# A change to a kernel

A Trainium2 kernel in raw Bass. Each change is traced through the code before it is run; then its result is given, and at the end why.

## The kernel

This version passes the check below. Parts that the changes do not touch are left out, as marked.

~~~python
import math
import concourse.bass as bass
from concourse import mybir
from contextlib import ExitStack
class Chain:
    def __init__(self, engine, done):
        self.engine, self.done, self.base, self.n, self.per, self.turn = engine, done, 0, 0, 0, 0
    def enter(self, turn, per):
        if not self.per:
            self.base += self.n
        self.turn, self.per, self.n = turn, per, 0
    def leave(self, turns):
        assert self.n == self.per, (self.n, self.per)
        self.base, self.per, self.turn, self.n = self.base + turns * self.per, 0, 0, 0
    def __call__(self, instruction):
        instruction.then_inc(self.done, 1)
        self.n += 1
        self.engine.wait_ge(self.done, self.turn * self.per + (self.base + self.n))
def await_turn(engine, sem, turn, per, value):
    if isinstance(turn, int):
        if per * turn + value > 0:
            engine.wait_ge(sem, per * turn + value)
    else:
        engine.wait_ge(sem, turn * per + value)
def gnn_moe_kernel(nc, x, src, dst, edge_weight, gnn_w, gate_w, gate_b, w1, b1, w2, b2, gamma, beta, out):
    fp32, bf16, i32, u32, i16 = mybir.dt.float32, mybir.dt.bfloat16, mybir.dt.int32, mybir.dt.uint32, mybir.dt.int16
    ALU, ACT, AX = mybir.AluOpType, mybir.ActivationFunctionType, mybir.AxisListType
    ds = bass.ds
    P = 128
    N, D = x.shape
    NE = src.shape[0]
    EX, _, F = w1.shape
    EPS = 1e-5
    NB = D // P
    NW = -(-N // P)
# ... lines 36 to 38 left out
    NP = NW * P
# ... lines 40 to 44 left out
    assert P * COLS >= NE > (P - 1) * COLS
    RESTE = NE - (P - 1) * COLS
    RG = 16
    SP_ = 32
    KR = SP_ // RG
    KG = 2 * KR
    QC = P * KG
    assert 2 * P * SP_ >= P * CT + NW * (RG - 1)
    PIECES = 3
# ... lines 54 to 63 stand in the diff
    FB = F // P
    MAXT = 2 * NP // P + EX
    NWT = MAXT // 2 + 1
    CAP = NP + P
    RW = 264
    TOKEN, CHOICE = D, D + 1
    slots_dram = nc.dram_tensor("slots", [EX * CAP, RW], fp32).ap()
    y_dram = nc.dram_tensor("expert_out", [2 * NP + 5 * P, D], fp32).ap()
    xn_dram = nc.dram_tensor("xn_rows", [NP, D], fp32).ap()
    recs_dram = nc.dram_tensor("edge_groups", [GROWS + NC * QC, 2 * RG], fp32).ap()
    ctx = ExitStack()
    with ctx:
        def sb(name, shape, dt):
            return ctx.enter_context(nc.sbuf_tensor(name, shape, dt))
        def bank(name, shape, dt=fp32):
            return ctx.enter_context(nc.psum_tensor(name, shape, dt))
        def sem(name):
            return ctx.enter_context(nc.semaphore(name))
# ... lines 82 to 89 stand in the diff
        upper = sb("upper", [P, P], bf16)
        ones_b = sb("ones_b", [P, P], bf16)
        nil = sb("nil", [P, D], bf16)
        x1 = sb("x1", [P, NWT, D], fp32)
        rstd2 = sb("rstd2", [P, NWT], fp32)
        shift2 = sb("shift2", [P, NWT], fp32)
        top2 = sb("top2", [P, NW, 2], fp32)
        first_w = sb("first_w", [P, NW], fp32)
        second_w = sb("second_w", [P, NW], fp32)
        gate_sb = sb("gate_sb", [P, NB, EX], fp32)
        gate_bb = sb("gate_bb", [P, EX], fp32)
        b1_cols = sb("b1_cols", [P, EX * FB], fp32)
        gathering = ctx.enter_context(ExitStack())
        def sb(name, shape, dt):
            return gathering.enter_context(nc.sbuf_tensor(name, shape, dt))
# ... lines 105 to 112 stand in the diff
            return prepare.enter_context(nc.sbuf_tensor(name, shape, dt))
        b1_rows = sb("b1_rows", [EX * FB, P], fp32)
        w_rows = sb("w_rows", [P, NB, D], fp32)
        src_i = sb("src_i", [P, COLS], i32)
        dst_e = sb("dst_e", [P, COLS], i32)
        wgt_e = sb("wgt_e", [P, COLS], fp32)
        win_i = sb("win_i", [P, COLS], i32)
        low_i = sb("low_i", [P, COLS], i32)
# ... lines 121 to 124 left out
        assert 3 * (TT + GR) * 4 >= VALUES * COLS * 2
        pieces = tables[:].rearrange("p q e -> p (q e)")[:, 0:VALUES * COLS // 2].bitcast(bf16).rearrange("p (e v b) -> p e v b", v=VALUES, b=2)
# ... lines 127 to 138 left out
        wmask = sb("wmask", [P, NW, NC], fp32)
        gw = sb("gw", [P, NW, NC], fp32)
        iota_wi = gw[:].bitcast(i32)
        padded = iota_wi.rearrange("p w c -> p (w c)")
        gsum = sb("gsum", [P, NW], fp32)
        wsum = sb("wsum", [P, NW], fp32)
# ... lines 145 to 151 stand in the diff
        dest_i = sb("dest_i", [P, KG, NC], i32)
        slot_i, row_n = (there[:].rearrange("p (t c) -> p t c", t=CT) for there in (win_i, src_i))
        RP, RJ, RM = 3, 2, 3
        place_at = 0
        def again(*shape):
            nonlocal place_at
# ... lines 158 to 171 left out
        recs = again(NC * KG, 2 * RG).rearrange("p (c k) (f s) -> p c k f s", c=NC, f=2)
        rec_rows = again(TBLK, P // RG, 2 * RG).rearrange("p b g (f s) -> p b g f s", f=2)
# ... lines 174 to 176 left out
        code_i = again(1, TT).bitcast(i32).rearrange("p a t -> p (a t)")
# ... lines 178 to 184 left out
        xn = [sb("xn", [P, WB, D], fp32), x1[:, NW:NW + WB, :]]
        zeros = x1[:, NW + WB:NWT, :]
        ZW = GROWS // P * 2 * RG // 4
        assert ZW <= (NWT - NW - WB) * D
        bk = [bank(f"bank{i}", [P, 512]) for i in range(8)]
        sums_at = [[bk[4 + q], bk[2 + q]] for q in range(2)]
# ... lines 191 to 200 left out
        dve_own = sem("dve_own")
        dve_steps = sem("dve_steps")
        act_steps = sem("act_steps")
        pe_steps = sem("pe_steps")
        pool_steps = sem("pool_steps")
        sp_steps = sem("sp_steps")
# ... lines 207 to 240 left out
        with nc.Block() as block:
            @block.sync
            def _(sp):
                def edges(to, given, there):
                    sp.dma_start(to[0:112, :], given[0:112 * COLS].rearrange("(p e) -> p e", e=COLS)).then_inc(there, 16)
                    sp.dma_start(to[112:P - 1, :], given[112 * COLS:(P - 1) * COLS].rearrange("(p e) -> p e", e=COLS)).then_inc(there, 16)
                    sp.dma_start(to[P - 1:P, 0:RESTE], given[(P - 1) * COLS:NE].rearrange("(p e) -> p e", p=1)).then_inc(there, 16)
# ... lines 248 to 251 left out
                for t in range(WT - 1):
                    sp.dma_start(x1[:, t * WB:(t + 1) * WB, :],
# ... lines 254 to 258 left out
                sp.dma_start(x1[0:LASTW, NW - 1, :], x[(NW - 1) * P:N, :]).then_inc(x_in[WT - 1], 16)
# ... lines 260 to 281 left out
            def _(pool):
# ... lines 283 to 300 left out
                pool.memset(x1[:, NW - 1, :], 0.0).then_inc(pads_set, 1)
# ... lines 302 to 316 left out
            def _(act):
# ... lines 318 to 339 left out
                for k, (numbers, unit) in enumerate(((low_i, 1.0), (code, 256.0), (dst_e, 65536.0))):
                    act.wait_ge(code_ready, k + 1)
                    act.activation(pieces[:, :, 2 * k, :], by_two(numbers), ACT.Copy, scale=unit).then_inc(pieces_set, 1)
                act.wait_ge(wgt_in, 48)
                act.activation(pieces[:, :, 1, :], by_two(wgt_e), ACT.Copy).then_inc(pieces_set, 1)
                act.wait_ge(left_ready, 1)
                act.activation(pieces[:, :, 3, :], by_two(wgt_e), ACT.Copy).then_inc(pieces_set, 1)
                deviations(0)
                deviations(1)
                for t in range(WT):
                    if t == 3:
                        act.wait_ge(placed, 1)
                        for h, rows in enumerate((iota_f, iota_next)):
                            act.activation(iota_rows[:, h * P:(h + 1) * P, :], rows[:, :, None].to_broadcast([P, P, 2]), ACT.Copy).then_inc(rows_set, 1)
# ... lines 354 to 356 left out
                act.wait_ge(w_t, NB)
                for b in range(NB):
                    act.activation(wT[:, b, :], bk[6][:, b * D:(b + 1) * D], ACT.Copy).then_inc(wT_ready, 1)
                act.wait_ge(b1_turned, 1)
                act.activation(b1_cols[:], bk[7][:, 0:EX * FB], ACT.Copy).then_inc(b1_taken, 1)
                act.wait_ge(rec_rows_in, 16 * TBLK)
                for b in range(TBLK):
                    m = min(P, TT - b * P)
                    act.activation(by_field[0:m, b, :, :].rearrange("p f (g s) -> p f g s", s=RG),
                                   rec_rows[0:m, b, :, :, :].rearrange("p g f s -> p f g s"), ACT.Copy).then_inc(fields_parted, 1)
            @block.vector
            def _(dve):
                link = Chain(dve, dve_own)
                v = nc.vector
                def factors(t):
# ... lines 372 to 374 left out
                    v.tensor_tensor(shift[:, these], minus_mean[:, these], rstd[:, these], ALU.mult).then_inc(shift_ready, 1)
                def mark(a):
                    c0, c1 = PARTS[a]
                    n = c1 - c0
                    for t0 in range(0, CT, 14):
                        v.tensor_tensor(hot[a][:, t0:t0 + 14, :, :],
                                        win_b[:, t0:t0 + 14, None, c0:c1].to_broadcast([P, 14, NW, n]),
                                        iota_w[:, None, :, 0:n].to_broadcast([P, 14, NW, n]), ALU.is_equal).then_inc(hot_ready[a], 1)
                def starts(a):
                    c0, c1 = PARTS[a]
                    n = c1 - c0
                    before, totals = (bk[2 * a + i][:, 0:NW * n] for i in range(2))
                    pad = padded[:, 0:NW * n]
                    dve.wait_ge(totals_ready[a], 2)
                    link(v.tensor_scalar(pad, totals, float(RG - 1), None, ALU.add))
                    link(v.tensor_scalar(pad, pad, RG.bit_length() - 1, None, ALU.arith_shift_right))
                    link(v.tensor_copy(groups[:, c0:c1, :], pad.rearrange("p (w c) -> p c w", c=n)))
                    link(v.tensor_tensor_scan(gend[:, c0:c1, :].rearrange("p c w -> p (c w)"), cmask[:, c0:c1, :].rearrange("p c w -> p (c w)"),
                                              groups[:, c0:c1, :].rearrange("p c w -> p (c w)"), 0.0, ALU.mult, ALU.add))
                    v.tensor_copy(gstart[:, c0:c1, NW], gend[:, c0:c1, NW - 1])
                    link(v.tensor_tensor(gstart[:, c0:c1, 0:NW], gend[:, c0:c1, :], groups[:, c0:c1, :], ALU.subtract))
                    link(v.scalar_tensor_tensor(cum[a][:, 2 * CB - 1, :, :], gstart[:, c0:c1, 0:NW].rearrange("p c w -> p w c"), float(RG),
                                                before.rearrange("p (w c) -> p w c", c=n), ALU.mult, ALU.add))
                added = numbers = 0
                def place(a):
                    nonlocal added, numbers
# ... lines 401 to 403 left out
                    for t in range(CT):
                        if t > 0:
                            dve.wait_ge(cum_added, added + t)
# ... lines 407 to 409 left out
                        if t % CB == CB - 1:
                            dve.wait_ge(cum_added, added + t + 1)
                            these, at = slice(t + 1 - CB, t + 1), (t + 1 - CB) % (2 * CB)
                            v.tensor_tensor(h16[:, these, :, :].rearrange("p t w c -> p (t w c)"), hot[a][:, these, :, :].rearrange("p t w c -> p (t w c)"),
                                            cum[a][:, at:at + CB, :, :].rearrange("p t w c -> p (t w c)"), ALU.mult).then_inc(numbered, 1)
                    added += CT
# ... lines 416 to 424 left out
                    link(v.tensor_scalar(row, slot, SP_.bit_length() - 1, None, ALU.arith_shift_right))
# ... lines 426 to 428 left out
                def destinations():
                    for c in range(NC):
                        v.memset(delta[:, c, NW:NW + 1], float(JUNK + c * QC))
                    link(v.tensor_copy(gw[:], groups[:].rearrange("p c w -> p w c")))
                    link(v.tensor_reduce(gsum[:], gw[:], AX.X, ALU.add))
                    link(v.tensor_scalar(wsum[:], gsum[:], float(LEAST), None, ALU.max))
                    link(v.tensor_tensor_scan(wend[:], ones[:, 0:NW], wsum[:], 0.0, ALU.mult, ALU.add))
                    link(v.tensor_tensor(wstart[:], wend[:], wsum[:], ALU.subtract))
                    link(v.tensor_tensor_scan(gpos.rearrange("p w c -> p (w c)"), wmask[:].rearrange("p w c -> p (w c)"),
                                              gw[:].rearrange("p w c -> p (w c)"), 0.0, ALU.mult, ALU.add))
                    link(v.tensor_tensor(gpos, gpos, gw[:], ALU.subtract))
                    link(v.tensor_tensor(gpos, gpos, wstart[:, :, None].to_broadcast([P, NW, NC]), ALU.add))
                    link(v.tensor_tensor(delta[:, :, 0:NW], gpos.rearrange("p w c -> p c w"), gstart[:, :, 0:NW], ALU.subtract))
                    v.tensor_copy(step[:, :, 0:1], delta[:, :, 0:1])
                    link(v.tensor_tensor(step[:, :, 1:NW + 1], delta[:, :, 1:NW + 1], delta[:, :, 0:NW], ALU.subtract))
                    for k in range(KG):
                        s = v.scalar_tensor_tensor(passed[:, k, :, :].rearrange("p c w -> p (c w)"), gstart[:].rearrange("p c w -> p (c w)"),
                                                   q_f[:, k:k + 1], step.rearrange("p c w -> p (c w)"), ALU.is_le, ALU.mult)
                    link(s)
                    link(v.tensor_reduce(dest_f[:], passed, AX.X, ALU.add))
# ... lines 449 to 463 stand in the diff
                    if n >= RP:
                        dve.wait_ge(permuted, n - RP + 1)
                    v.tensor_tensor(rowhot[n % RP], iota_rows[:, None, :, :].to_broadcast([P, HB, 2 * P, 2]),
                                    row_b[:, c, ts].rearrange("p (h b) -> p h b", b=2)[:, :, None, :].to_broadcast([P, HB, 2 * P, 2]), ALU.is_equal).then_inc(rowhot_ready, 1)
                    if n >= RJ:
                        dve.wait_ge(fields_ready, n - RJ + 1)
                    v.tensor_tensor(colhot[n % RJ], iota_rows[:, None, 0:SP_, :].to_broadcast([P, HB, SP_, 2]),
                                    place_b[:, c, ts].rearrange("p (h b) -> p h b", b=2)[:, :, None, :].to_broadcast([P, HB, SP_, 2]), ALU.is_equal).then_inc(colhot_ready, 1)
                def fill(n):
# ... lines 473 to 477 left out
                    v.tensor_tensor(fields[n % RM], colhot[n % RJ][:, :, None, :, :].to_broadcast([P, HB, VALUES, SP_, 2]),
                                    pieces[:, pairs, :, None, :].to_broadcast([P, HB, VALUES, SP_, 2]),
                                    ALU.mult).then_inc(fields_ready, 1)
# ... lines 481 to 488 left out
                v.tensor_copy(iota_f[:], iota_i[:])
                v.tensor_scalar(iota_next[:], iota_i[:], float(P), None, ALU.add)
# ... lines 491 to 498 left out
                v.tensor_scalar(win_i[:], src_i[:], SH, None, ALU.arith_shift_right)
# ... lines 500 to 506 left out
                v.tensor_scalar(dst_e[:], dst_e[:], 8, None, ALU.arith_shift_right).then_inc(code_ready, 1)
                mark(1)
                dve.wait_ge(pieces_set, 4)
                v.tensor_tensor(by_two(wgt_e), by_two(wgt_e), pieces[:, :, 1, :], ALU.subtract).then_inc(left_ready, 1)
                starts(0)
                place(0)
# ... lines 513 to 515 left out
                place(1)
# ... lines 517 to 522 left out
                link(v.tensor_tensor(pieces[:, :, 5, :], by_two(wgt_e), pieces[:, :, 3, :], ALU.subtract))
# ... lines 524 to 534 left out
                v.memset(row_f[:, TT:TT + GR], 0.0)
                v.memset(wgt_f[:, TT:TT + GR], 0.0)
                v.memset(dst_i[:, TT:TT + GR], 0)
                for b in range(TBLK):
                    m = min(P, TT - b * P)
                    dve.wait_ge(recs_turned, b + 1)
                    here = slice(b * P, b * P + m)
                    v.tensor_copy(wgt_f[:, here], bk[b % 4][:, P:P + m])
                    link(v.tensor_copy(code_i[:, here], bk[b % 4][:, 0:m]))
                    dve.sem_inc(tables_ready, 1)
                    v.tensor_scalar(dst_i[:, here], code_i[:, here], SH + 1, None, ALU.arith_shift_right)
                    link(v.tensor_scalar(code_i[:, here], code_i[:, here], TWO - 1, None, ALU.bitwise_and))
                    v.tensor_copy(row_f[:, here], code_i[:, here])
            @block.tensor
            def _(pe):
                pe.wait_ge(consts, 9)
                def count(a):
                    c0, c1 = PARTS[a]
                    n = NW * (c1 - c0)
                    for t0 in range(0, CT, 14):
                        pe.wait_ge(hot_ready[a], t0 // 14 + 1)
                        for i, by in enumerate((upper, ones_b)):
                            for t in range(t0, t0 + 14):
                                s = nc.tensor.matmul(bk[2 * a + i][:, 0:n], by[:], hot[a][:, t, :, :].rearrange("p w c -> p (w c)"),
# ... lines 559 to 564 left out
                for b in range(NB):
                    for a in range(NB):
                        s = nc.tensor.transpose(bk[6][:, b * D + a * P:b * D + (a + 1) * P], w_rows[:, a, b * P:(b + 1) * P], ident[:])
                    s.then_inc(w_t, 1)
                pe.wait_ge(b1_in, 16)
                nc.tensor.transpose(bk[7][:, 0:EX * FB], b1_rows[:], ident[0:EX * FB, 0:EX * FB]).then_inc(b1_turned, 1)
# ... lines 571 to 582 left out
                for b in range(TBLK):
                    m = min(P, TT - b * P)
                    pe.wait_ge(fields_parted, b + 1)
                    if b >= 4:
                        pe.wait_ge(tables_ready, b - 3)
                    for f in range(2):
                        s = nc.tensor.transpose(bk[b % 4][:, f * P:f * P + m], by_field[0:m, b, f, :], ident[0:m, 0:m])
                    s.then_inc(recs_turned, 1)
# ... lines 591 to 614 stand in the diff
                window(w, w % 2)
            with engine.Fori(2, NW // 2) as i:
# ... lines 617 to 707 stand in the diff
                    for b in range(NB):
                        s = nc.tensor.transpose(bk[2 + q][:, b * P:(b + 1) * P], agg[q][:, b * P:(b + 1) * P], ident[:])
                    s.then_inc(agg_turned, 1)
# ... lines 711 to 738 stand in the diff
            @block.scalar
            def _(act):
                def turned(w, q):
# ... lines 742 to 747 stand in the diff
                    act.sem_inc(act_steps, 1)
# ... lines 749 to 756 stand in the diff
            with engine.Fori(0, (WT - 3) // 2) as i:
                body(i * 2 + 1, 1, 2)
                body(i * 2 + 2, 0, 2)
            body(WT - 2, 1, 1)
            body(WT - 1, 0, 0)
        def sb(name, shape, dt):
            return ctx.enter_context(nc.sbuf_tensor(name, shape, dt))
# ... lines 764 to 769 left out
        counts_i = sb("counts_i", [1, EX], i32)
        ntiles_i = sb("ntiles_i", [1, EX], i32)
        ntiles_f = sb("ntiles_f", [1, EX], fp32)
        ends_f = sb("ends_f", [1, EX], fp32)
        tiles_i = sb("expert_tiles_i", [1, EX + 1], i32)
        w1_sb = sb("w1_sb", [P, 2, NB, F], fp32)
# ... lines 776 to 782 left out
        def load_w1(engine, e, q):
            engine.dma_start(w1_sb[:, q, :, :], w1[ds(e, 1), :, :].rearrange("e (b p) f -> p (e b) f", p=P)).then_inc(w1_in[q], 16)
        def load_w2(engine, e, q):
            engine.dma_start(w2_sb[:, q, :, :], w2[ds(e, 1), :, :].rearrange("e (b p) d -> p (e b) d", p=P)).then_inc(w2_in[q], 16)
        gate_stage = ctx.enter_context(ExitStack())
        def sb(name, shape, dt):
            return gate_stage.enter_context(nc.sbuf_tensor(name, shape, dt))
# ... lines 790 to 797 left out
        xgT = sb("xgT", [P, 2, 2, NB, P], fp32)
# ... lines 799 to 807 left out
        slot_i = sb("slot_i", [P, 2, K2], i32)
# ... lines 809 to 830 left out
        def fill(engine, q):
            engine.wait_ge(counts_ready, 1)
            with engine.Fori(0, EX // 2) as i:
                e = i * 2 + q
                count = engine.value_load(counts_i[0:1, ds(e, 1)], min_val=0, max_val=NP)
                engine.dma_start(slots_dram[ds(e * CAP + count, P), :], filler[:, q, :]).then_inc(filled[q], 16)
        with nc.Block() as block:
# ... lines 838 to 849 left out
            def _(pool):
                def body(t, q, more):
                    pool.wait_ge(slots_ready, t + 1)
                    pool.wait_ge(xr_ready, t + 1)
                    pool.sem_inc(pool_steps, 1)
                    for n in range(K2):
                        pool.indirect_dma_start(slots_dram, bass.IndirectOffsetOnAxis(ap=slot_i[:, q, n:n + 1], axis=0),
                                                xr[q][:, n // 2, :], None).then_inc(sent[q], 16)
# ... lines 858 to 861 left out
            def _(act):
# ... lines 863 to 869 left out
                def rows(t, q):
                    await_turn(act, sent[q], t, 8 * K2, -8 * K2 * q)
# ... lines 872 to 875 left out
                def body(t, q, more):
                    act.wait_ge(norm2_ready, t + 1)
                    await_turn(act, xg_turned, t, NPAIR, 0)
                    act.sem_inc(act_steps, 1)
                    for j in range(WB):
                        norm(xg[:, j, :], t, j).then_inc(xg_ready, 1)
                    for g, windows in enumerate(PAIRED):
                        n = len(windows)
                        act.wait_ge(xg_turned, t * NPAIR + (g + 1))
                        await_turn(act, gated, t, NPAIR, g - 1)
                        act.activation(xgT[:, g % 2, 0:n, :, :], bk[g % 2][:, 0:n * D].rearrange("p (w b n) -> p w b n", w=n, b=NB),
                                       ACT.Copy).then_inc(xgT_ready, 1)
                    if more > 0:
                        deviations(t + 1)
                    rows(t, q)
# ... lines 891 to 897 left out
            def _(pe):
                def turn_windows(t, g):
                    pe.wait_ge(xg_ready, t * WB + (PAIRED[g][-1] + 1))
                    await_turn(pe, xgT_ready, t, NPAIR, g - 1)
# ... lines 902 to 906 left out
                def body(t, q, more):
                    await_turn(pe, logits_taken, t, 1, 0)
                    turn_windows(t, 0)
                    for g, windows in enumerate(PAIRED):
                        if g + 1 < NPAIR:
                            turn_windows(t, g + 1)
                        pe.wait_ge(xgT_ready, t * NPAIR + (g + 1))
                        for w, j in enumerate(windows):
                            for b in range(NB):
                                s = nc.tensor.matmul(bk[2][:, j * EX:(j + 1) * EX], xgT[:, g % 2, w, b, :], gate_sb[:, b, :],
                                                     start=b == 0, stop=b == NB - 1)
                        s.then_inc(gated, 1)
                    pe.wait_ge(hot_ready, t + 1)
                    nc.tensor.matmul(bk[3][:, 0:K2 * EX], upper[:], hot[:].rearrange("p n e -> p (n e)"),
                                     start=True, stop=False, skip_group_check=True)
                    for n in range(1, K2):
                        nc.tensor.matmul(bk[3][:, n * EX:K2 * EX], ones_b[:], hot[:, 0:K2 - n, :].rearrange("p n e -> p (n e)"),
                                         start=False, stop=False, skip_group_check=True)
                    nc.tensor.matmul(bk[3][:, 0:K2 * EX].rearrange("p (n e) -> p n e", e=EX), ones_b[:],
                                     carry[:, None, :].to_broadcast([P, K2, EX]),
                                     start=False, stop=True, skip_group_check=True).then_inc(ranked, 1)
                window_turns(pe, body)
                pe.wait_ge(counted, 1)
                nc.tensor.matmul(bk[0][0:1, 0:EX], ones_b[:, 0:1], carry[:], start=True, stop=True).then_inc(counted, 1)
            @block.vector
            def _(dve):
                link = Chain(dve, gate_own)
                v = nc.vector
                def measure(t):
# ... lines 936 to 938 left out
                    dve.sem_inc(dve_steps, 1)
# ... lines 940 to 948 left out
                def body(t, q, more):
# ... lines 950 to 963 left out
                    dve.sem_inc(dve_steps, 1)
# ... lines 965 to 984 left out
                    await_turn(dve, sent[q], t, 8 * K2, -8 * K2 * q)
# ... lines 986 to 1017 left out
                v.tensor_tensor(gap[:], top2[:, :, 1], top2[:, :, 0], ALU.subtract).then_inc(gap_ready, 1)
# ... lines 1019 to 1025 left out
        def sb(name, shape, dt):
            return expert_stage.enter_context(nc.sbuf_tensor(name, shape, dt))
# ... lines 1028 to 1062 left out
        with nc.Block() as block:
            @block.sync
            def _(sp):
                def tile(i, e, q, s, lo):
                    sp.wait_ge(xt_turned, s + 1)
                    sp.wait_ge(xt_read, s + 1)
                    sp.dma_start(xt[:], slots_dram[ds((e * CAP + (s - lo) * P).with_bounds(min_val=0, max_val=EX * CAP - P), P), :]).then_inc(xt_in, 16)
# ... lines 1070 to 1075 left out
                sp.sem_inc(sp_steps, 1)
# ... lines 1077 to 1084 left out
                def tile(i, e, q, s, lo):
                    pool.wait_ge(y_ready, s + 2)
                    pool.sem_inc(pool_steps, 1)
                    with pool.If((s & 1) == 0):
                        pool.indirect_dma_start(y_dram, bass.IndirectOffsetOnAxis(ap=to_i[:, 0, :], axis=0),
                                                y_sb[:, 0, :], None).then_inc(y_sent[0], 16)
                    with pool.Else():
                        pool.indirect_dma_start(y_dram, bass.IndirectOffsetOnAxis(ap=to_i[:, 1, :], axis=0),
                                                y_sb[:, 1, :], None).then_inc(y_sent[1], 16)
                    pool.nop()
# ... lines 1095 to 1099 left out
            def _(act):
                act.sem_inc(hT_ready, 1)
                def tile(i, e, q, s, lo):
                    act.wait_ge(down_done, s + 1)
                    for f in range(FB):
                        act.wait_ge(up_done, s * FB + (f + 1))
                        act.activation(hT[:, f, :], bk[f][:, 0:P], ACT.Relu,
                                       bias=b1_cols[:, ds(e * FB + f, 1)]).then_inc(hT_ready, 1)
                    act.activation(half_of(xn2, s), half_of(x1, s), ACT.Identity,
                                   bias=shift2[:, ds(s >> 1, 1)], scale=rstd2[:, ds(s >> 1, 1)]).then_inc(xn2_ready, 1)
                def end(i, e, q, hi):
# ... lines 1111 to 1120 left out
            def _(pe):
# ... lines 1122 to 1129 left out
                def start(i, e, q):
                    pe.wait_ge(w1_in[q], i * 16 + 16)
                    pe.sem_inc(pe_steps, 1)
                def tile(i, e, q, s, lo):
                    pe.wait_ge(xtT_ready, s + 1)
                    pe.wait_ge(hT_ready, s * FB + 1)
                    for f in range(FB):
                        for b in range(NB):
                            m = nc.tensor.matmul(bk[f][:, 0:P], w1_sb[:, q, b, f * P:(f + 1) * P], xtT[:, b, :],
                                                 start=b == 0, stop=b == NB - 1)
                        m.then_inc(up_done, 1)
                    pe.wait_ge(xt_in, s * 16 + 32)
                    turn_tile()
                    pe.wait_ge(y_ready, s + 1)
                    pe.wait_ge(w2_in[q], i * 16 + 16)
                    for f in range(FB):
                        pe.wait_ge(hT_ready, s * FB + (f + 2))
                        m = nc.tensor.matmul(bk[5][:, 0:D], hT[:, f, :], w2_sb[:, q, f, :], start=f == 0, stop=f == FB - 1)
                    m.then_inc(down_done, 1)
                experts(pe, start, tile, nothing)
            @block.vector
            def _(dve):
                link = Chain(dve, expert_own)
                v = nc.vector
                def take_tile():
                    v.tensor_copy(held[:], xt[:, TOKEN:CHOICE + 1]).then_inc(xt_read, 1)
                    v.tensor_copy(xtT[:], bk[4][:, 0:D].rearrange("p (b n) -> p b n", b=NB)).then_inc(xtT_ready, 1)
# ... lines 1157 to 1164 left out
                def tile(i, e, q, s, lo):
                    dve.wait_ge(xt_read, s + 2)
                    v.tensor_scalar(other[:], held[:, 1:2], iota_f[:, ds(e, 1)], float(NP), ALU.not_equal, ALU.mult).then_inc(expert_own, 1)
                    dve.wait_ge(expert_own, s * 2 + 2)
                    dve.wait_ge(y_sent[0], (s >> 1) * 16 + 16)
                    dve.wait_ge(y_sent[1], ((s + 1) >> 1) * 16 + 16)
                    v.tensor_tensor(to_i[:, ds(s & 1, 1), :].rearrange("p a b -> p (a b)"), other[:], held[:, 0:1], ALU.add).then_inc(expert_own, 1)
                    dve.wait_ge(expert_own, s * 2 + 3)
                    dve.wait_ge(xt_turned, s + 3)
                    dve.wait_ge(up_done, s * FB + FB)
                    take_tile()
                    dve.wait_ge(down_done, s + 2)
                    v.tensor_tensor(y_sb[:, ds(s & 1, 1), :].rearrange("p a d -> p (a d)"), bk[5][:, 0:D], b2_b[:, ds(e, 1), :].rearrange("p e d -> p (e d)"), ALU.add).then_inc(y_ready, 1)
                    dve.wait_ge(xn2_ready, s + 1)
                    v.tensor_tensor(half_of(x1, s), half_of(x1, s), beta_b[:, ds((s & 1) * (D // 2), D // 2)], ALU.add)
# ... lines 1180 to 1182 left out
        def sb(name, shape, dt):
            return last_stage.enter_context(nc.sbuf_tensor(name, shape, dt))
# ... lines 1185 to 1201 left out
        last_ready = sem("last_ready")
# ... lines 1203 to 1206 left out
        with nc.Block() as block:
            @block.sync
            def _(sp):
                def load(t, q):
                    for k, (to, there) in enumerate(((ya[q], ya_in[q]), (yb[q], yb_in[q]))):
                        sp.dma_start(to[:], y_dram[ds(t * (WB * P) + k * NP, WB * P), :].rearrange("(w p) d -> p w d", p=P)).then_inc(there, 16)
                def body(t, q, more):
                    if more == 2:
                        sp.wait_ge(y_summed, t + 1)
                        load(t + 2, q)
                    if more > 0:
                        for k, (w, n) in enumerate(HALVES):
                            sp.wait_ge(out_ready, t * 2 + (k + 1))
                            sp.dma_start(out[ds(t * (WB * P) + w * P, n * P), :].rearrange("(w p) d -> p w d", p=P),
                                         o[q][:, w:w + n, :]).then_inc(out_sent[q], 16)
# ... lines 1222 to 1227 left out
                sp.wait_ge(last_ready, 1)
# ... lines 1229 to 1233 left out
            def _(act):
                def body(t, q, more):
                    act.wait_ge(mv3_ready, t + 1)
                    act.activation(std3[:], mv3[:, :, 1], ACT.Sqrt, bias=eps[:]).then_inc(std3_ready, 1)
                    act.wait_ge(norm3_ready, t + 1)
                    for j in range(WB):
                        s = act.activation(o[q][:, j, :], o[q][:, j, :], ACT.Identity, bias=sh3[:, j:j + 1], scale=rs3[:, j:j + 1])
                        if j + 1 in (HALVES[1][0], WB):
                            s.then_inc(yn_ready, 1)
                window_turns(act, body)
            @block.gpsimd
            def _(pool):
                def body(t, q, more):
                    for k, (w, n) in enumerate(HALVES if more else [(0, LATE)]):
                        here = o[q][:, w:w + n, :]
                        pool.wait_ge(yn_ready, t * 2 + (k + 1))
                        pool.tensor_tensor(here, here, gamma_b[:, None, :].to_broadcast([P, n, D]), ALU.mult).then_inc(scaled, 1)
                        pool.wait_ge(scaled, t * 2 + (k + 1))
                        pool.sem_inc(pool_steps, 1)
                        pool.tensor_tensor(here, here, x1[:, ds(t * WB + w, n), :], ALU.add).then_inc(out_ready, 1)
                window_turns(pool, body)
            @block.vector
            def _(dve):
                link = Chain(dve, last_own)
                v = nc.vector
                def add_first(t, q):
                    dve.wait_ge(ya_in[q], t * 8 + (16 - 8 * q))
                    dve.sem_inc(dve_steps, 1)
# ... lines 1262 to 1265 left out
                def body(t, q, more):
# ... lines 1267 to 1271 left out
                    await_turn(dve, out_sent[q], t, 16, -16 * q)
                    dve.sem_inc(dve_steps, 1)
# ... lines 1274 to 1280 left out
                    dve.sem_inc(dve_steps, 1)
# ... lines 1282 to 1285 left out
                    await_turn(dve, yn_ready, t, 2, 0)
# ... lines 1287 to 1297 left out
                dve.sem_inc(last_ready, 1)
# ... lines 1299 to 1320 left out
~~~

## The check

Each version is built for the chip and then run in the instruction-level simulator with its race detector on. The run must end, and the outputs must be finite and agree with the reference within bounds. A version can fail by a data race, a semaphore race, a deadlock, NaN or inf, wrong values, a read of memory that it has not written, or a refusal by the build. The simulator fills memory that was never written with NaN and refuses most reads of bytes that still belong to an earlier tile. The race detector takes semaphore waits and drains, with what follows from them, as order. Queue order serves between TensorE's matmuls and transposes, except in the row-tile case below; on another engine it does not order a compute instruction's write after an earlier compute instruction's read, whatever the distance. It also counts as data races, when nothing orders them, two engines on one PSUM bank and 32-partition quadrant, reads included; two matmuls from different row tiles of one tiling mode into one bank and quadrant; and two Pool instructions in which different Q7 cores both read or both write the same 16 partitions, the cores being counted from each operand's start partition. A wait on an engine's compute instruction covers its earlier compute instructions. Most reads of SBUF or PSUM bytes last written under another tensor's name are refused, padding included.

## Change 1, to the kernel above

~~~diff
--- before.py
+++ after.py
@@ -54,10 +54,10 @@
     PARTS = [(0, 4), (4, 14)]
     TB = 14
     TWO = 2 * P
-    LEAST = 3 * P // RG
+    LEAST = 4 * P // RG
     NBATCH = CT // TB
-    GR = 16
-    TT = -(-(-(-NE // P) + 3 * NW + 1) // GR) * GR
+    GR = 32
+    TT = -(-(-(-NE // P) + 4 * NW + 1) // GR) * GR
     TBLK = -(-TT // P)
     GROWS = TT * (P // RG)
     JUNK = GROWS
@@ -82,8 +82,8 @@
         ones = sb("ones", [P, P], fp32)
         ident = sb("ident", [P, P], fp32)
         iota_i = sb("iota_i", [P, P], i32)
-        iota_f = sb("iota_f", [P, P], fp32)
-        iota_next = sb("iota_next", [P, P], fp32)
+        iota_two = sb("iota_two", [P, 2 * P], fp32)
+        iota_f, iota_next = (iota_two[:, h * P:(h + 1) * P] for h in range(2))
         part_i = sb("part_i", [P, 1], i32)
         part_f = sb("part_f", [P, 1], fp32)
         eps = sb("eps", [P, 1], fp32)
@@ -105,8 +105,7 @@
         wT = sb("wT", [P, NB, D], fp32)
         tables = sb("tables", [P, 3, TT + GR], fp32)
         dst_i, row_f, wgt_f = tables[:, 0, :].bitcast(i32), tables[:, 1, :], tables[:, 2, :]
-        first_i = sb("first_i", [1, NW + 1], i32)
-        tail_i = sb("tail_i", [1, NW], i32)
+        quad_i = sb("quad_i", [1, NW + 1], i32)
         rings_i = sb("rings_i", [1, 1], i32)
         prepare = ctx.enter_context(ExitStack())
         def sb(name, shape, dt):
@@ -145,7 +144,7 @@
         wend = sb("wend", [P, NW], fp32)
         wstart = sb("wstart", [P, NW], fp32)
         wend_i = sb("wend_i", [1, NW], i32)
-        size_i = sb("size_i", [1, NW], i32)
+        last_i = sb("last_i", [1, NW], i32)
         q_i = sb("q_i", [P, KG], i32)
         q_f = sb("q_f", [P, KG], fp32)
         dest_f = sb("dest_f", [P, KG, NC], fp32)
@@ -449,15 +448,13 @@
                     link(v.tensor_tensor(dest_f[:], dest_f[:], q_f[:, :, None].to_broadcast([P, KG, NC]), ALU.add))
                     v.tensor_copy(dest_i[:], dest_f[:]).then_inc(dest_ready, 1)
                     tile_shift = (P // RG).bit_length() - 1
-                    v.memset(first_i[:, 0:1], 0)
+                    v.memset(quad_i[:, 0:1], 1)
                     link(v.tensor_copy(wend_i[:], wend[0:1, :]))
-                    link(v.tensor_scalar(first_i[:, 1:NW + 1], wend_i[:], tile_shift, None, ALU.arith_shift_right))
-                    link(v.tensor_tensor(size_i[:], first_i[:, 1:NW + 1], first_i[:, 0:NW], ALU.subtract))
-                    link(v.tensor_scalar(size_i[:], size_i[:], 1.0, None, ALU.subtract))
-                    link(v.tensor_scalar(size_i[:], size_i[:], 1, None, ALU.arith_shift_right))
-                    v.scalar_tensor_tensor(tail_i[:], size_i[:], 2.0, first_i[:, 0:NW], ALU.mult, ALU.add)
-                    link(v.tensor_scalar(rings_i[:], first_i[:, NW:NW + 1], float(GR), None, ALU.add))
+                    link(v.tensor_scalar(last_i[:], wend_i[:], tile_shift, None, ALU.arith_shift_right))
+                    link(v.tensor_scalar(rings_i[:], last_i[:, NW - 1:NW], float(GR), None, ALU.add))
                     v.tensor_scalar(rings_i[:], rings_i[:], GR.bit_length() - 1, None, ALU.arith_shift_right)
+                    link(v.tensor_scalar(last_i[:], last_i[:], 2, None, ALU.arith_shift_right))
+                    v.tensor_scalar(quad_i[:, 1:NW + 1], last_i[:], 2.0, 1.0, ALU.mult, ALU.add)
                 def hots(n):
                     c, b = divmod(n, NBATCH)
                     ts = slice(b * TB, (b + 1) * TB)
@@ -591,24 +588,25 @@
         prepare.close()
         def sb(name, shape, dt):
             return gathering.enter_context(nc.sbuf_tensor(name, shape, dt))
-        hbuf = sb("hbuf", [P, GR, D], fp32)
+        PR = GR // 2
+        hbuf = sb("hbuf", [P, 1 + PR, 2, D], fp32)
         ix = sb("ix", [P, GR], i32)
-        picks = [sb(f"pick{q}", [P, P], fp32) for q in range(4)]
+        marks = sb("marks", [P, 2, GR], fp32)
+        picks = sb("picks", [P, 2, 2, 2 * P], fp32)
         agg = [sb(f"agg{q}", [P, D], fp32) for q in range(2)]
         aggT = [sb(f"aggT{q}", [P, NB, P], fp32) for q in range(2)]
-        gathered = [sem(f"gathered{k}") for k in range(GR)]
-        ix_in = [sem(f"ix_in{h}") for h in range(2)]
-        rows_in = sem("rows_in")
+        gathered = [sem(f"gathered{j}") for j in range(PR)]
+        ix_set = sem("ix_set")
+        marks_set = sem("marks_set")
         pick_ready = sem("pick_ready")
+        pair_in = sem("pair_in")
         used = sem("used")
-        last_ready = sem("last_pick_ready")
         closed = sem("closed")
         agg_ready = sem("agg_ready")
         agg_turned = sem("agg_turned")
         aggT_ready = sem("aggT_ready")
         projected = sem("projected")
         x1_added = sem("x1_added")
-        BIAS = 2
         HALF = GR // 2
         def window_pairs(engine, window):
             for w in range(4):
@@ -617,91 +615,71 @@
                 window(i * 2, 0)
                 window(i * 2 + 1, 1)
             window(NW - 1, 0)
-        def window_tiles(engine, w):
-            first = engine.value_load(first_i[0:1, ds(w, 1)], min_val=0, max_val=TT)
-            tail = engine.value_load(tail_i[0:1, ds(w, 1)], min_val=2, max_val=TT)
-            end = engine.value_load(first_i[0:1, ds(w + 1, 1)], min_val=3, max_val=TT)
-            return first, tail, end
+        def ring_turns(engine, body):
+            rings = engine.value_load(rings_i[0:1, 0:1], min_val=2, max_val=TT // GR)
+            body(0)
+            with engine.Fori(1, rings) as i:
+                body(i)
         with nc.Block() as block:
             @block.sync
             def _(sp):
-                def load_ix(i, h):
-                    sp.dma_start(ix[:, h * HALF:(h + 1) * HALF], dst_i[:, ds(i * GR + h * HALF, HALF)]).then_inc(ix_in[h], 16)
                 def body(i):
-                    for k in range(GR):
-                        sp.wait_ge(gathered[k], i * 16 + 16)
-                        sp.sem_inc(rows_in, 1)
-                        if k % HALF == HALF - 1:
-                            load_ix(i + 1, k // HALF)
-                rings = sp.value_load(rings_i[0:1, 0:1], min_val=2, max_val=TT // GR)
-                for h in range(2):
-                    load_ix(0, h)
-                body(0)
-                with sp.Fori(1, rings) as i:
-                    body(i)
-                for h in range(2):
-                    sp.wait_ge(ix_in[h], rings * 16 + 16)
-                sp.sem_inc(sp_steps, 1)
+                    for j in range(PR):
+                        sp.wait_ge(gathered[j], i * 32 + 32)
+                        sp.wait_ge(pick_ready, i * PR + (j + 1))
+                        sp.sem_inc(pair_in, 1)
+                ring_turns(sp, body)
             @block.gpsimd
             def _(pool):
                 def body(i):
-                    for k in range(GR):
-                        if k % HALF == 0:
-                            pool.wait_ge(ix_in[k // HALF], i * 16 + 16)
-                        await_turn(pool, used, i, GR, k + 1 + BIAS - GR)
+                    for j in range(PR):
+                        if j % (PR // 2) == 0:
+                            pool.wait_ge(ix_set, i * 2 + (j // (PR // 2) + 1))
+                        await_turn(pool, used, i, PR, j + 1 - PR)
                         pool.sem_inc(pool_steps, 1)
-                        pool.indirect_dma_start(hbuf[:, k, :], None, xn_dram,
-                                                bass.IndirectOffsetOnAxis(ap=ix[:, k:k + 1], axis=0)).then_inc(gathered[k], 16)
-                rings = pool.value_load(rings_i[0:1, 0:1], min_val=2, max_val=TT // GR)
-                body(0)
-                with pool.Fori(1, rings) as i:
-                    body(i)
+                        for k in range(2):
+                            pool.indirect_dma_start(hbuf[:, 1 + j, k, :], None, xn_dram,
+                                                    bass.IndirectOffsetOnAxis(ap=ix[:, 2 * j + k:2 * j + k + 1], axis=0)).then_inc(gathered[j], 16)
+                ring_turns(pool, body)
             @block.vector
             def _(dve):
-                link = Chain(dve, dve_own)
                 v = nc.vector
-                def pick(s, n, q):
-                    rows = (iota_f, iota_next)[q]
-                    return v.tensor_scalar(picks[n][:], rows[:], row_f[:, ds(s, 1)], wgt_f[:, ds(s, 1)], ALU.is_equal, ALU.mult)
-                def add(w):
-                    dve.wait_ge(projected, w + 1)
-                    here = x1[:, ds(w, 1), :].rearrange("p w d -> p (w d)")
-                    v.tensor_tensor(here, here, bk[4 + add.q][:, 0:D], ALU.add).then_inc(x1_added, 1)
-                def window(w, q):
-                    first, tail, end = window_tiles(dve, w)
-                    with dve.Fori(first, tail, 2) as s:
+                def number(i, h):
+                    v.tensor_copy(ix[:, h * HALF:(h + 1) * HALF], dst_i[:, ds(i * GR + h * HALF, HALF)]).then_inc(ix_set, 1)
+                def body(i):
+                    if isinstance(i, int):
+                        number(0, 0)
+                        number(0, 1)
+                    else:
+                        dve.wait_ge(pick_ready, i * PR)
+                        dve.sem_inc(dve_steps, 1)
+                    v.tensor_copy(marks[:], tables[:, 1:3, ds(i * GR, GR)]).then_inc(marks_set, 1)
+                    dve.wait_ge(marks_set, i + 1)
+                    dve.sem_inc(dve_steps, 1)
+                    for j in range(PR):
+                        await_turn(dve, used, i, PR, j - 1)
+                        dve.sem_inc(dve_steps, 1)
                         for k in range(2):
-                            dve.wait_ge(used, s + (k + 1))
-                            dve.sem_inc(dve_steps, 1)
-                            pick(s + k, k, q).then_inc(pick_ready, 1)
-                    with dve.Fori(0, end - tail) as j:
-                        dve.wait_ge(used, tail + j * 2 + 1)
-                        dve.sem_inc(dve_steps, 1)
-                        pick((tail + j).with_bounds(min_val=0, max_val=TT - 1), 2, q).then_inc(pick_ready, 1)
-                    await_turn(dve, closed, w, 1, 0)
-                    pick(end, 3, q).then_inc(last_ready, 1)
-                    if not isinstance(w, int) or w >= 3:
-                        add.q = 1 - q
-                        add(w - 3)
-                window(0, 0)
-                window(1, 1)
-                window(2, 0)
-                with dve.Fori(1, NW // 2) as i:
-                    window(i * 2 + 1, 1)
-                    window(i * 2 + 2, 0)
-                for w in range(NW - 3, NW):
-                    add.q = w % 2
-                    add(w)
+                            s = v.tensor_scalar(picks[:, j % 2, k, :], iota_two[:], marks[:, 0, 2 * j + k:2 * j + k + 1],
+                                                marks[:, 1, 2 * j + k:2 * j + k + 1], ALU.is_equal, ALU.mult)
+                        s.then_inc(pick_ready, 1)
+                        if j == 2 and not isinstance(i, int):
+                            number(i, 1)
+                        if j == PR // 2 + 2:
+                            number(i + 1, 0)
+                ring_turns(dve, body)
             @block.tensor
             def _(pe):
-                def add(s, q, k):
-                    return nc.tensor.matmul(bk[q][:, 0:D], picks[k][:], hbuf[:, ds(s & (GR - 1), 1), :].rearrange("p k d -> p (k d)"),
-                                            start=False, stop=False, skip_group_check=True)
-                def tile(s, q, k):
-                    pe.wait_ge(rows_in, s + 1)
-                    pe.wait_ge(pick_ready, s + 1)
-                    pe.sem_inc(pe_steps, 1)
-                    add(s, q, k).then_inc(used, 1)
+                def quad(s, q):
+                    place = s & (PR - 1)
+                    for j in range(2):
+                        pe.wait_ge(pair_in, s + j)
+                        pe.sem_inc(pe_steps, 1)
+                        for k in range(2):
+                            m = nc.tensor.matmul(bk[q][:, 0:D], picks[:, j, k, q * P:(q + 1) * P],
+                                                 hbuf[:, ds(place + j, 1), k, :].rearrange("p s d -> p (s d)"),
+                                                 start=False, stop=False, skip_group_check=True)
+                        yield m
                 def turn(w, q):
                     pe.wait_ge(agg_ready, w + 1)
                     await_turn(pe, aggT_ready, w, 1, -1)
@@ -711,28 +689,28 @@
                 def project(w, q):
                     pe.wait_ge(aggT_ready, w + 1)
                     await_turn(pe, x1_added, w, 1, -1)
+                    nc.tensor.matmul(bk[4 + q][:, 0:D], ident[:], x1[:, ds(w, 1), :].rearrange("p w d -> p (w d)"), start=True, stop=False)
                     for b in range(NB):
-                        s = nc.tensor.matmul(bk[4 + q][:, 0:D], aggT[q][:, b, :], wT[:, b, :], start=b == 0, stop=b == NB - 1)
+                        s = nc.tensor.matmul(bk[4 + q][:, 0:D], aggT[q][:, b, :], wT[:, b, :], start=False, stop=b == NB - 1)
                     s.then_inc(projected, 1)
                 def window(w, q):
-                    first, tail, end = window_tiles(pe, w)
+                    first = pe.value_load(quad_i[0:1, ds(w, 1)], min_val=1, max_val=TT // 2)
+                    end = pe.value_load(quad_i[0:1, ds(w + 1, 1)], min_val=3, max_val=TT // 2)
                     await_turn(pe, agg_ready, w, 1, -1)
                     nc.tensor.matmul(bk[q][:, 0:D], nil[:, 0:P], nil[:], start=True, stop=False, skip_group_check=True)
-                    with pe.Fori(first, tail, 2) as s:
-                        for k in range(2):
-                            tile(s + k, q, k)
-                    with pe.Fori(tail, end) as s:
-                        tile(s, q, 2)
-                    pe.wait_ge(rows_in, end + 1)
-                    pe.wait_ge(last_ready, w + 1)
-                    pe.sem_inc(pe_steps, 1)
-                    add(end, q, 3).then_inc(closed, 1)
+                    with pe.Fori(first, end, 2) as s:
+                        for m in quad(s, q):
+                            m.then_inc(used, 1)
+                    for m in quad(end, q):
+                        pass
+                    m.then_inc(closed, 1)
                     if not isinstance(w, int) or w >= 1:
                         turn(w - 1, 1 - q)
                     if not isinstance(w, int) or w >= 2:
                         project(w - 2, q)
-                pe.sem_inc(used, BIAS)
                 window_pairs(pe, window)
+                pe.wait_ge(closed, NW)
+                pe.sem_inc(used, PR)
                 turn(NW - 1, 0)
                 project(NW - 2, 1)
                 project(NW - 1, 0)
@@ -742,6 +720,9 @@
                     act.wait_ge(agg_turned, w + 1)
                     await_turn(act, projected, w, 1, -1)
                     act.activation(aggT[q][:], bk[2 + q][:, 0:D].rearrange("p (b n) -> p b n", b=NB), ACT.Copy).then_inc(aggT_ready, 1)
+                def added(w, q):
+                    act.wait_ge(projected, w + 1)
+                    act.activation(x1[:, ds(w, 1), :].rearrange("p w d -> p (w d)"), bk[4 + q][:, 0:D], ACT.Copy).then_inc(x1_added, 1)
                 def window(w, q):
                     act.wait_ge(closed, w + 1)
                     await_turn(act, agg_turned, w, 1, -1)
@@ -749,8 +730,12 @@
                     act.activation(agg[q][:], bk[q][:, 0:D], ACT.Copy).then_inc(agg_ready, 1)
                     if not isinstance(w, int) or w >= 1:
                         turned(w - 1, 1 - q)
+                    if not isinstance(w, int) or w >= 2:
+                        added(w - 2, q)
                 window_pairs(act, window)
                 turned(NW - 1, 0)
+                added(NW - 2, 1)
+                added(NW - 1, 0)
         gathering.close()
         def window_turns(engine, body):
             body(0, 0, 2)
~~~

### Trace

1. Hunks in order.
- LEAST goes 24 to 32 groups, GR 16 to 32, and TT gets 4 tiles per window. This touches `tables`, `GROWS` and `ZW`.
- `iota_f` and `iota_next` become slices of `iota_two`.
- `first_i`/`tail_i` give way to `quad_i`, and `size_i` to `last_i`.
- `destinations` computes `quad_i` and `rings_i`.
- `hbuf` becomes [P, 17, 2, D]; `marks` and `picks` [P, 2, 2, 256] are new. Semaphores `ix_set`, `marks_set` and `pair_in` replace `ix_in`, `rows_in` and `last_pick_ready`.
- SP, Pool, DVE and PE loops become ring or quad loops.
- Adding x1 moves from DVE to a PE identity matmul into bk[4+q], and ACT copies the result back.

2. Tables. A tile is 8 groups, so LEAST = 32 is 4 tiles. `last_i = wend >> 3`, then `>> 2`, then `2*x + 1`. A window spans at least 4 tiles, so the quad number rises by at least 1 per window: `quad_i[1]` is at least 3 and every Fori(first, end, 2) makes at least one trip. Padding of a window is at most max(14, 32) groups, 4 tiles, so last <= NE/P + 4*NW < TT. With last <= TT-1 and TT a multiple of 32, end <= TT/2 - 1, inside the stated maximum. `rings_i = (last + 32) >> 5` covers the whole quad of `last`.

3. Chain in `destinations`. `last_i` is written and linked; `rings_i` is read from it under link, so the in-place `>> 2` follows a completed read. The `quad_i` write follows the link on `last_i`. The unlinked in-place shift of `rings_i` follows the linked add. The memset covers column 0 only, the last write columns 1 to NW. All read bytes are written.

4. Sizes. The assert on `ZW` depends on TT through ZW = TT/16*8. NE, NW and EX are not printed, so it cannot be settled. If CT is 56, NE is about 100000; a guess of NW = 49 gives TT = 992 and ZW = 496, under two spare windows of 512. `hbuf` grows from 16 KiB to 34 KiB, but it is opened after `prepare.close()`, which frees many [P, COLS] and one-hot buffers. `tables` grows by under 1 KiB. The total cannot be formed.

5. Slots. Pair p (from 0) is gathered to hbuf slot 1 + p%16. PE at s = p+1 (odd for the quad's first) uses place = s & 15: s=1 gives 1, 2; s=15 gives 15, 16; s=17 gives 1, 2. These match, and place + j <= 16 < 17. Picks slot p%2 equals PE's j since s-1 is even. Half q*P of the pick selects the window's parity; a quad spans at most two neighbouring windows, so the other's rows drop out. At an exact boundary the end quad adds zeros.

6. `used`. Only the Fori trips increment it, one per pair; window 0 leaves end-1, and window 1 begins with that same quad. The pick of pair p waits for p-1, so pair p-2 is consumed. The gather waits for p-15, so pair p-16 is consumed. Can the end quad starve? Its second pick, pair `end`, needs used >= end-1, which the loop has just given. No cycle arises there.

7. Last window. Let E be the end quad's first pair. After `pe.wait_ge(closed, NW)`, `used` becomes E+16. The last pick needs rings*16 - 2 and rings*16 - 16 <= E, so nothing hangs. Gathers up to rings*16-1 overwrite pairs at most E-1, which are truly consumed. SP waits for all gathers before the block ends.

8. `pair_in`. SP waits `gathered[j] >= i*32+32`, the full sum of two DMAs, and the next ring's DMAs on that semaphore need `used`, which follows SP's wait. Only the full value is waited for, so the two DMAs sharing it are harmless (the Trainium skill's DMA page asks for the full count). PE at s waits pair_in >= s+j, pair s-1+j. Right.

9. `ix`. Counts: 1, 2 in ring 0, 3 at ring 0 j=10, 4 at ring 1 j=2; Pool needs 2i+1 and 2i+2. `number(i, 1)` follows used >= 16i+1. Either pair 16i is consumed or the window end has passed it, since E >= 16i; ring i-1's gathers have finished.

10. `number(i+1, 0)` follows used >= 16i+9, meant to prove gathers of pairs 16i to 16i+7 done. In the last ring PE's bonus of 16 can meet it. If E-16i is 0, 2 or 4, pairs up to 16i+7 are not all covered, and DVE writes ix[0:16] while a gather may read it. With E-16i >= 6 it is safe. This depends on the data: with the guess of step 4, groups are about 6250 + 686*0.47 = 6571, last about 821, 821 mod 32 = 21, E-16i = 10. Safe under that guess, not proved.

11. Picks beyond E+1. Pick p=E+4 overwrites pick E+2, which nobody reads; both are DVE writes, and the wait on `used` is already met. The stated queue limit names a write after an earlier read; here it is write after write with no reader. The Trainium skill does not say. A small doubt stays.

12. `marks`. Written after pick_ready >= i*16, so ring i-1's picks have read it; read after marks_set >= i+1. Scalars are fp32 [P,1] in SBUF, legal. Lookahead dst_i reads end at rings*32+16 <= TT+GR, and the tail is memset.

13. Project and add. PE `project(w-2)` runs in window w, waits for x1_added >= w-3, given by added(w-4), which ran in ACT's window w-2. bk[4+q] was last read by exactly that added(w-4). The identity matmul has start=True, the others accumulate. ACT `turned(w-1)` needs projected >= w-2, from PE's window w-1. `added(w-2)` needs w-1, from PE's window w. Tail: project(NW-2), project(NW-1) against added(NW-3), all served. x1's write by ACT follows `projected`, so follows PE's read. x1's padding rows are zeroed. ident is fp32, so the sum keeps fp32 scale.

14. Weighing. Waits, slots and counts close, the bonus of 16 included. The riskiest new access is the lookahead copy into `ix` in the last ring, closed by `await_turn(dve, used, i, PR, j - 1)` only when E sits far enough into the ring, which the estimated sizes suggest. Next come the unread overwritten picks, and an unseen space or `ZW` assert. The forecast is a pass, with a data race as the main alternative.

Verdict before the run: it passes the check (chance of passing: 66 in 100).

### Result

The version failed with a data race.

~~~text
RaceCondition: Single-core race (core 0)
WRITE(picks) without proper synchronization with prior op WRITE(picks) which is DVE instruction #1425, but this WRITE is only synchronized with DVE instructions through #1424.
Prior Instruction I-4405 : DVE TensorScalarPtr out=[dt.float32@picks_set:[[1024, 128], [1, 256]]] in=[dt.float32@iota_two_set:[[256, 128], [1, 256]], dt.float32@marks_set+24:[[64, 128], [1, 1]], dt.float32@marks_set+56:[[64, 128], [1, 1]]] op0=AluOpType.is_equal reverse0=False op1=AluOpType.mult reverse1=False apply_transpose=False is_tensor_scalar_addr=False is_scalar_tensor_tensor=False is_tensor_tensor_scan=False negate_second_output=False 
Current Instruction I-4417 : DVE TensorScalarPtr out=[dt.float32@picks_set:[[1024, 128], [1, 256]]] in=[dt.float32@iota_two_set:[[256, 128], [1, 256]], dt.float32@marks_set+28:[[64, 128], [1, 1]], dt.float32@marks_set+60:[[64, 128], [1, 1]]] op0=AluOpType.is_equal reverse0=False op1=AluOpType.mult reverse1=False apply_transpose=False is_tensor_scalar_addr=False is_scalar_tensor_tensor=False is_tensor_tensor_scan=False negate_second_output=False 
~~~

## Trying a fix

Step 11 found it. marks_set+24 and +28 are columns 24 and 28: DVE picks j=12 (#1425) and j=14, both k=0, in picks[:, 0, 0]; E sits at 10. Overwriting needs pick_ready from p-2. The same bonus weakens step 10's ix copy, which needs pair_in.

~~~diff
--- before.py
+++ after.py
@@ -659,4 +659,7 @@
                     for j in range(PR):
                         await_turn(dve, used, i, PR, j - 1)
+                        await_turn(dve, pick_ready, i, PR, j - 1)
+                        if j == PR // 2 + 2:
+                            await_turn(dve, pair_in, i, PR, PR // 2)
                         dve.sem_inc(dve_steps, 1)
                         for k in range(2):
~~~

Waiting for pick_ready >= i*PR + j - 1 covers pick p-2, both halves, whether or not the tensor engine read it. The pair_in wait proves the gathers of a ring's first eight pairs done before ix is overwritten; those need only older picks, earlier `ix` copies and consumed pairs, so no cycle forms. Increments not counted come from the same engine, in order. What remains is a second fault later in the kernel, such as one in the projection or the last windows. Chance of passing: 84 in 100.

The patched version passed the check.

The run confirms that the `pick_ready` wait orders the overwrites; it was not run on a chip. The reported race is removed, though the overwritten picks were never read, so the wait changes no output. The `pair_in` wait was not tested alone: with E-16i = 10, `used` >= 16i+9 still comes from real consumption, so it adds nothing at this size and guards `ix` only where E sits earlier in the last ring. DVE still runs on after the bonus. It gives up only starting an unread pick before the pick two earlier is complete.

## Why change 1 failed

By the check's rule, waits and drains make order, and queue order, which serves between TensorE's matmuls and transposes except in the row-tile case, does not serve between DVE's compute instructions, so two DVE writes of the same bytes need a wait or a drain that orders them. Before the change, DVE made picks only for tiles that PE used, and each overwrite was ordered through a consumed pick. On a chip nothing is harmed: by the code no matmul reads picks past the end quad.

The trace in hindsight. Step 11 named the very pair, "Pick p=E+4 overwrites pick E+2", and let it go as a small doubt because nobody reads it and the stated queue limit names write after read. That assumed that a race needs a reader and that DVE order serves between writes. The check takes waits and drains as order and exempts only TensorE, so this unordered overlap should have been ranked as a certain race once E-16i = 10, the trace's own estimate. Step 6 took `used` as proof of consumption, which the bonus does not give for later picks.

Step 14 was also wrong that the waits close with the bonus included, since after it no wait orders pick E+4 behind pick E+2. It then ranked the `ix` copy of step 10 as riskier. The inferred E-16i = 10 makes it safe: `number(i + 1, 0)` follows used >= 16i+9, below the bonus. The patched version puts a `pair_in` wait in front of it all the same, which matters only for other data.

To carry over. When a ring's producer runs past its last consumer on a bulk semaphore increment, check which earlier writes that increment really covers. Outside TensorE this check wants two writes of one slot ordered by a wait or a drain, directly or through other engines, even if nobody reads them.
